# A change to a kernel

A Trainium2 kernel in raw Bass for eight cores. Each change is traced through the code before it is run; then its result is given, and at the end why.

## The inputs

From the reference program:

~~~python
kernel_name = 'mk_seq_postln_d1_jaxref_1024_d87385'
def setup_inputs(seed: int = 0):
    np.random.seed(seed)
    _w = jnp.asarray
    def _L0_attn_setup():
        import jax, jax.numpy as jnp
        import numpy as np
        SEQ_LEN = 2048
        DIM_EMB = 1024
        DIM_K = 1024
        DIM_V = 1024
        BATCH = 4
        key = jax.random.key(seed)
        kx, kq, kk, kv, ko = jax.random.split(key, 5)
        s = DIM_EMB ** (-0.5)
        return {'x': jax.random.normal(kx, (BATCH, SEQ_LEN, DIM_EMB), dtype=jnp.float32), 'Wq': jax.random.normal(kq, (DIM_EMB, DIM_K), dtype=jnp.float32) * s, 'Wk': jax.random.normal(kk, (DIM_EMB, DIM_K), dtype=jnp.float32) * s, 'Wv': jax.random.normal(kv, (DIM_EMB, DIM_V), dtype=jnp.float32) * s, 'Wo': jax.random.normal(ko, (DIM_V, DIM_V), dtype=jnp.float32) * DIM_V ** (-0.5)}
    _L0_attn_in = _L0_attn_setup()
    def _L0_ffn_setup():
        import jax, jax.numpy as jnp
        import numpy as np
        DIM = 1024
        HIDDEN = 3072
        SCALE = 1.0 / 127.0
        def _dequant(w_int, dtype):
            return w_int.astype(dtype) * jnp.asarray(SCALE, dtype)
        key = jax.random.key(seed)
        k_x, k_g, k_u, k_d = jax.random.split(key, 4)
        x = jax.random.normal(k_x, (4, 2048, DIM), dtype=jnp.float32)
        w_gate = jax.random.randint(k_g, (HIDDEN, DIM), -127, 128, dtype=jnp.int32)
        w_up = jax.random.randint(k_u, (HIDDEN, DIM), -127, 128, dtype=jnp.int32)
        w_down = jax.random.randint(k_d, (DIM, HIDDEN), -127, 128, dtype=jnp.int32)
        return {'x': x, 'w_gate': w_gate, 'w_up': w_up, 'w_down': w_down}
    _L0_ffn_in = _L0_ffn_setup()
    _d = {
        "L0_attn_x": _L0_attn_in["x"],
        "L0_attn_Wq": _L0_attn_in["Wq"],
        "L0_attn_Wk": _L0_attn_in["Wk"],
        "L0_attn_Wv": _L0_attn_in["Wv"],
        "L0_attn_Wo": _L0_attn_in["Wo"],
        "L0_ffn_w_gate": _L0_ffn_in["w_gate"],
        "L0_ffn_w_up": _L0_ffn_in["w_up"],
        "L0_ffn_w_down": _L0_ffn_in["w_down"],
    }
    _x0 = _d["L0_attn_x"]
    _d["L0_attn_x"] = jax.random.normal(jax.random.fold_in(jax.random.key(seed), 1), (16, 2048, 1024), dtype=_x0.dtype)
    del _x0
    return _d
~~~

## The kernel

This version passes the check below. Parts that the changes do not touch are left out, as marked.

~~~python
import numpy as np
import concourse.bass as bass
import concourse.mybir as mybir
from concourse.bass_utils import run_bass_kernel_spmd
F32 = mybir.dt.float32
BF16 = mybir.dt.bfloat16
I32 = mybir.dt.int32
AF = mybir.ActivationFunctionType
ALU = mybir.AluOpType
AX = mybir.AxisListType
P = 128
S = 2048
D = 1024
H = 3072
NT = S // P
ND = D // P
NH = H // P
NG = NT // 4
SEQ_PER_CORE = 2
N_CORES = 8
NU = SEQ_PER_CORE * NT
NB = SEQ_PER_CORE * NG
INV_SQRT_DK = 1.0 / 32.0
DEQ = 1.0 / 127.0
EPS = 1e-5
KB = 1024
NXR = 3
NXT = 6
NV = 18
NE = 3
LAG = 2
NTP = 4
NHP = NH // 2
NBLK = NU // 2
ITS = ([(hp, tp) for tp0 in (0, 2) for hp in (0, 1) for tp in (tp0, tp0 + 1)]
       + [(hp, tp) for hp in range(2, NHP) for tp in range(NTP)])
NIT = len(ITS)
G_MM = 14
G_DVE = 12
G_ACT = 6
D_MM = 7
D_DVE = 8
LEAD = 10
def q_index(G, m):
    return m if G == 0 else step_index(4 * (G - 1) + m // 2) + m % 2
def step_index(u):
    return 8 + 4 * min(u, NU - 4) + 2 * max(u - (NU - 4), 0)
def v_index(u, h):
    return step_index(u) + (2 if u < NU - 4 else 0) + h
def build_program():
    nc = bass.Bass("TRN2", target_bir_lowering=False)
    x_d = nc.dram_tensor("x", [SEQ_PER_CORE, S, D], F32, kind="ExternalInput")
    xt_d = nc.dram_tensor("xt", [SEQ_PER_CORE, NG, P, ND, 512], F32, kind="ExternalInput")
    wqt_d = nc.dram_tensor("wqt", [2, 4, P, 2, 512], F32, kind="ExternalInput")
    wkt_d = nc.dram_tensor("wkt", [2, 4, P, 2, 512], F32, kind="ExternalInput")
    wvt_d = nc.dram_tensor("wvt", [2, 4, P, 2, 512], F32, kind="ExternalInput")
    wo_d = nc.dram_tensor("wo", [2, 4, P, 2, 512], F32, kind="ExternalInput")
    wgu_d = nc.dram_tensor("wgu", [NH, P, 2, ND, P], I32, kind="ExternalInput")
    wdt_d = nc.dram_tensor("wdt", [12, P, 4, 512], I32, kind="ExternalInput")
    out_d = nc.dram_tensor("out", [SEQ_PER_CORE, S, D], F32, kind="ExternalOutput")
    y_dram = nc.dram_tensor("ydram", [SEQ_PER_CORE * S, D], F32, kind="Internal")
    ybf_dram = nc.dram_tensor("ybf", [SEQ_PER_CORE * S, D], BF16, kind="Internal")
    wdx_dram = nc.dram_tensor("wdx", [12, P, 7, 512], BF16, kind="Internal")
    h_dram = nc.dram_tensor("hdram", [NBLK, P, NH, 256], BF16, kind="Internal")
    PS = nc.alloc_psum_tensor("PS", [P, 4096], F32)
    avail = nc.sbuf_bytes_remaining - 1024
    backing = nc.alloc_sbuf_tensor("backing", [P, avail], mybir.dt.uint8)
    base = nc.lookup_mloc(backing).addr
    def at(name, off, shape, dtype):
        return nc.alloc_sbuf_tensor_at(name, list(shape), dtype, offset=base + off)
    def bank(k, width=512):
        return PS[:, k * 512:k * 512 + width]
    identb = at("identb", 0, [P, P], BF16)
# ... lines 74 to 76 left out
    ri = at("ri", 576, [P, 4], F32)
    mhalf = at("mhalf", 608, [P, 1], F32)
    stats = at("stats", 640, [P, 2, 2, 6], F32)
    mv = at("mv", 736, [P, 2, 2], F32)
    ve = at("ve", 768, [P, 2], F32)
    rstd = at("rstd", 800, [P, 2], F32)
    shift = at("shift", 832, [P, 2], F32)
    xr = [at(f"xr{i}", 2 * KB + 4 * KB * i, [P, D], F32) for i in range(NXR)]
    R = 14 * KB
    A = at("A", R, [P, ND, D], BF16)
    B = at("B", R + 16 * KB, [P, ND, D], BF16)
    wq = [at(f"wq{i}", R + 32 * KB + 8 * KB * i, [P, ND, 512], BF16) for i in range(2)]
    wk = [at(f"wk{i}", R + 130 * KB + 8 * KB * i, [P, ND, 512], BF16) for i in range(2)]
    wv = [at(f"wv{i}", R + 96 * KB + 8 * KB * i, [P, ND, 512], BF16) for i in range(2)]
    wo = [at(f"wo{i}", R + 112 * KB + 8 * KB * i, [P, ND, 512], BF16) for i in range(2)]
    xT = [at(f"xT{i}", R + 48 * KB + 8 * KB * i, [P, ND, 512], BF16) for i in range(NXT)]
    qT = [at(f"qT{i}", R + 32 * KB + 8 * KB * i, [P, ND, 512], BF16) for i in range(2)]
    V = [at(f"v{i}", R + (96 + 2 * i) * KB, [P, D], BF16) for i in range(NV)]
    E = [at(f"E{i}", o * KB, [P, S], BF16) for i, o in enumerate((146, 150, 154))]
    ET = [at(f"ET{i}", o * KB, [P, NT, P], BF16) for i, o in enumerate((158, 162, 166))]
    WA = [at(f"wa{i}", (14 + 14 * i) * KB, [P, 2, ND, P], BF16) for i in range(2)]
    WB = [at(f"wb{i}", (18 + 14 * i) * KB, [P, 2, ND, P], BF16) for i in range(2)]
    WS = [[at(f"ws{i}{j}", (22 + 14 * i + 2 * j) * KB, [P, 2, 4, P], BF16) for j in range(3)] for i in range(2)]
    ra = [at(f"ra{i}", o * KB, [P, ND, 512], BF16) for i, o in enumerate((170, 78, 198, 94))]
    rb = [at(f"rb{i}", o * KB, [P, ND, 512], BF16) for i, o in enumerate((178, 86, 102, 122))]
    ys = [[at(f"ys{i}{j}", o * KB, [P, 4, 512], BF16) for j, o in enumerate(of)]
          for i, of in enumerate(((186, 190, 194), (46, 50, 138), (110, 114, 118), (130, 134, 142)))]
    tmp = [at(f"tmp{i}", o * KB, [P, 512], F32) for i, o in enumerate([42, 44, 158, 160, *range(54, 70, 2)])]
    Tg, Cg, Tu, Cu, s12, s21 = [tmp[2 * i:2 * i + 2] for i in range(6)]
    wst = at("wst", 70 * KB, [P, 7, 512], BF16)
    hst = [at(f"hst{i}", o * KB, [P, 4, 2, 256], BF16) for i, o in enumerate((146, 154, 166))]
    def wd_comp(name, of):
        return [at(f"{name}{i}", o * KB, [P, 4, 512], BF16) for i, o in enumerate(of)]
    wd12 = wd_comp("wd12", (14, 18, 22))
    wd21 = wd_comp("wd21", (150, 162, 170))
    wds0 = wd_comp("wds0", (174, 178, 182))
    wd22 = wd_comp("wd22", (186, 190, 194))
    wd11 = wd_comp("wd11", (46, 50, 78))
    wds21 = wd_comp("wds21", (82, 86, 90))
    wds12 = wd_comp("wds12", (138, 102, 106))
    wd_all = (wd12, wd21, wds0, wd22, wd11, wds21, wds12)
    wd_place = (1, 2, 6, 3, 0, 5, 4)
    hb = [at(f"hb{i}", o * KB, [P, NH, 256], BF16) for i, o in enumerate((110, 122, 54))]
    hs = [[at(f"hs{i}{j}", o * KB, [P, 12, P], BF16) for j, o in enumerate(of)]
          for i, of in enumerate(((198, 201, 10), (134, 142, 146), (66, 69, 72)))]
    dT = [at(f"dT{i}", (42 + 2 * i) * KB, [P, 512], F32) for i in range(2)]
    xd = [at(f"xd{i}", o * KB, [P, D], F32) for i, o in enumerate((2, 6, 28, 32))]
    def sem(name):
        return nc.alloc_semaphore(name=name)
    wq_in = [[sem(f"wq_in{a}{i}") for i in range(4)] for a in range(2)]
    wk_in = [[sem(f"wk_in{a}{i}") for i in range(4)] for a in range(2)]
    wv_in = [[sem(f"wv_in{a}{i}") for i in range(4)] for a in range(2)]
    wo_in = [[sem(f"wo_in{a}{i}") for i in range(4)] for a in range(2)]
    xt_in = [sem(f"xt_in{i}") for i in range(NXT)]
    w_in = [sem(f"w_in{i}") for i in range(2)]
    wd_in = [sem(f"wd_in{i}") for i in range(7)]
    wst_in = sem("wst_in")
    wst_out = sem("wst_out")
    xr_in = [sem(f"xr_in{i}") for i in range(NXR)]
    yt_in = [sem(f"yt_in{i}") for i in range(NTP)]
    xd_in = [sem(f"xd_in{i}") for i in range(4)]
    hb_in = [sem(f"hb_in{i}") for i in range(3)]
# ... lines 139 to 147 left out
    pe_gu = sem("pe_gu")
    pe_dn = sem("pe_dn")
    act_wp = sem("act_wp")
    act_proj = sem("act_proj")
    act_exp = sem("act_exp")
    act_g = sem("act_g")
    act_d = sem("act_d")
    act_nrm = sem("act_nrm")
    dve_wp = sem("dve_wp")
    dve_nmax = sem("dve_nmax")
    dve_ri = sem("dve_ri")
    dve_res = sem("dve_res")
    dve_d = sem("dve_d")
    dve_st = sem("dve_st")
    dve_mv = sem("dve_mv")
    dve_nrm = sem("dve_nrm")
    dve_g = sem("dve_g")
    dve_w = sem("dve_w")
    dve_ws = sem("dve_ws")
    dve_yc = sem("dve_yc")
    dve_hs = sem("dve_hs")
    pool_const = sem("pool_const")
    pool_w = sem("pool_w")
    pool_yc = sem("pool_yc")
    pool_shift = sem("pool_shift")
    pool_ve = sem("pool_ve")
    pool_rstd = sem("pool_rstd")
    def y_stores(u):
        return 16 * (u // NXR + 1)
    def h_stores(it, sl):
        return 16 * ((it - sl) // 3 + 1)
    def pe_program(e):
        for p in range(2):
            lw, rw = (wq, wk) if p == 0 else (wv, wo)
            l_in, r_in = (wq_in, wk_in) if p == 0 else (wv_in, wo_in)
            for quad in range(4):
                a, b = divmod(quad, 2)
                first = (4 * p + quad) % 2 * 4
                for kc in range(ND):
# ... lines 187 to 189 left out
                    for i in range(4):
                        if kc == 0 and 4 * p + quad >= 2:
                            done = 2 * (4 * p + quad - 2) + i // 2 + 1
                            e.wait_ge(dve_wp if i % 2 else act_wp, done)
                        mm = e.matmul(bank(first + i), lw[a][:, kc, i * P:(i + 1) * P], rw[b][:, kc, :],
                                      start=kc == 0, stop=kc == ND - 1)
# ... lines 196 to 210 left out
        def project_v(u):
            c = (u % 4) * P
            for h in range(2):
                n = v_index(u, h)
                e.wait_ge(act_proj, n - 1)
                for dc in range(ND):
                    mm = e.matmul(bank(4 + (n + 1) % 2), xT[(u // 4) % NXT][:, dc, c:c + P],
                                  B[:, dc, h * 512:(h + 1) * 512], start=dc == 0, stop=dc == ND - 1)
                mm.then_inc(pe_proj, 1)
        def scores(u):
            s, t = divmod(u, NT)
            g, j = divmod(t, 4)
            q = qT[(u // 4) % 2]
            e.wait_ge(act_proj, q_index(u // 4, ND - 1) + 1)
            if u == 0:
                e.wait_ge(pool_const, 2)
            else:
                e.wait_ge(act_exp, u)
            for c in range(g + 1):
                w = 512 if c < g else (j + 1) * P
                for dc in range(ND):
                    mm = e.matmul(bank(c, w), q[:, dc, j * P:(j + 1) * P], xT[(4 * s + c) % NXT][:, dc, 0:w],
                                  start=dc == 0, stop=dc == ND - 1)
                    if c == g and dc == 0:
                        e.matmul(PS[:, c * 512 + j * P:c * 512 + (j + 1) * P], identb[:], maskb[:],
                                 start=False, stop=False)
            mm.then_inc(pe_sc, 1)
        def attend(u):
            s, t = divmod(u, NT)
            e.wait_ge(et_in[u % NE], 16 * (u // NE + 1))
            e.wait_ge(act_proj, v_index(u, 1) + 1)
            if u > 0:
                e.wait_ge(dve_res, u)
            for h in range(2):
                for k in range(t + 1):
                    mm = e.matmul(bank(6 + h), ET[u % NE][:, k, :], V[(s * NT + k) % NV][:, h * 512:(h + 1) * 512],
                                  start=k == 0, stop=k == t)
            mm.then_inc(pe_att, 1)
        for m in range(ND):
            project_q(0, m)
        for u in range(NU):
            if u // 4 + 1 < NB:
# ... lines 253 to 256 left out
            if u >= LAG:
                attend(u - LAG)
        for u in range(NU - LAG, NU):
            attend(u)
        def gate_up(it):
            hp, tp = ITS[it]
            b = hp % 2
            bk = [bank((6 * it + j) % 8) for j in range(6)]
            gp, gq, up, uq, gr, ur = bk
            M = it * G_DVE
            def product(out, w, y, start):
                for dc in range(4):
                    mm = e.matmul(out, w[:, dc, :], y[:, dc, :], start=start and dc == 0, stop=dc == 3,
                                  skip_group_check=not start)
                mm.then_inc(pe_gu, 1)
            def w_ready(n):
                if tp == 0 and hp < 2:
                    e.wait_ge(pool_w, 5 * hp + n)
                elif tp == 0:
                    e.wait_ge(dve_w, 5 * (hp - 2) + n)
            if tp == 0:
                e.wait_ge(w_in[b], 32 * (hp // 2 + 1))
            if hp == 0:
                if tp < 2:
                    e.wait_ge(dve_yc, tp + 1)
                else:
                    e.wait_ge(pool_yc, tp - 1)
            if it == 0:
                e.wait_ge(act_exp, NU)
                e.wait_ge(act_proj, v_index(NU - 1, 1) + 1)
            if it == 1:
                e.wait_ge(dve_res, NU)
            if it >= 2:
                e.wait_ge(dve_g, M - 2 * G_DVE + 10)
# ... lines 291 to 294 left out
            if it >= 1:
                e.wait_ge(dve_g, M - G_DVE + 7)
            product(up, WA[b][:, 1, 0:4], rb[tp][:, 0:4], True)
            if it >= 1:
                e.wait_ge(dve_g, M - G_DVE + 8)
            product(uq, WB[b][:, 1, 4:8], ra[tp][:, 4:8], True)
            if it >= 1:
                e.wait_ge(dve_g, M - G_DVE + 9)
            w_ready(1)
            product(gr, WS[b][0][:, 0], ys[tp][0], True)
            if it >= 1:
                e.wait_ge(dve_g, M - G_DVE + 11)
            product(ur, WS[b][0][:, 1], ys[tp][0], True)
# ... lines 308 to 327 left out
        def down(blk):
            p, q, r = [bank(3 * (blk % 2) + j) for j in range(3)]
            h, (h0, h1, h2) = hb[blk % 3], hs[blk % 3]
            M = blk * D_DVE
            def product(out, a, w, start):
                for hc in range(12):
                    if blk == 0 and hc % 4 == 0:
                        e.wait_ge(wd_in[wd_all.index(w)], 16 * (hc // 4 + 1))
                    mm = e.matmul(out, a[:, hc, :], w[hc // 4][:, hc % 4, :],
                                  start=start and hc == 0, stop=hc == 11,
                                  skip_group_check=not start)
                mm.then_inc(pe_dn, 1)
            e.wait_ge(hb_in[blk % 3], 16 * (blk // 3 + 1))
            if blk == 0:
                e.wait_ge(dve_g, (NIT - 2) * G_DVE + 10)
            elif blk == 1:
                e.wait_ge(dve_g, (NIT - 1) * G_DVE + 11)
            else:
                e.wait_ge(dve_d, M - 2 * D_DVE + 7)
            product(p, h[:, 0:12, 0:P], wd12, True)
            if blk == 0:
                e.wait_ge(dve_g, (NIT - 2) * G_DVE + 12)
            elif blk >= 2:
                e.wait_ge(dve_d, M - 2 * D_DVE + 8)
            product(q, h[:, 12:24, P:256], wd21, True)
            if blk == 0:
                e.wait_ge(dve_g, (NIT - 1) * G_DVE + 7)
            e.wait_ge(dve_hs, 5 * blk + 1)
            product(r, h0, wds0, True)
            e.wait_ge(act_d, blk + 1)
            e.wait_ge(dve_hs, 5 * blk + 2)
            product(p, h1, wd22, False)
            e.wait_ge(dve_d, M + 1)
            e.wait_ge(dve_hs, 5 * blk + 3)
            product(q, h2, wd11, False)
            e.wait_ge(dve_d, M + 5)
            e.wait_ge(dve_hs, 5 * blk + 4)
            product(p, h[:, 12:24, 0:P], wds21, False)
            e.wait_ge(dve_d, M + 6)
            e.wait_ge(dve_hs, 5 * blk + 5)
            product(q, h[:, 0:12, P:256], wds12, False)
        for it in range(NIT):
# ... lines 370 to 372 left out
    def act_program(e):
# ... lines 374 to 382 left out
        def evict(n, dst):
            e.wait_ge(pe_proj, n + 1)
            e.copy(dst, bank(4 + (n + 1) % 2)).then_inc(act_proj, 1)
        for m in range(ND):
            evict(q_index(0, m), qT[0][:, m, :])
        for u in range(NU):
            G = u // 4 + 1
# ... lines 390 to 401 left out
        for it in range(NIT):
            k = it % 2
            gp, gq, up, uq, gr, ur = [bank((6 * it + j) % 8) for j in range(6)]
            M = it * G_MM
            e.wait_ge(pe_gu, M + 1)
            e.copy(Tg[k][:], gp).then_inc(act_g, 1)
            e.wait_ge(pe_gu, M + 3)
            if it >= 2:
                e.wait_ge(dve_g, (it - 1) * G_DVE)
            e.copy(Tu[k][:], up).then_inc(act_g, 1)
            e.wait_ge(pe_gu, M + 7)
            e.activation(s12[k][:], gp, AF.Silu, scale=DEQ).then_inc(act_g, 1)
            e.wait_ge(pe_gu, M + 8)
            e.activation(s21[k][:], gq, AF.Silu, scale=DEQ).then_inc(act_g, 1)
            e.wait_ge(dve_g, it * G_DVE + 7)
            e.activation(gr, Cg[k][:], AF.Silu, scale=DEQ).then_inc(act_g, 1)
            e.wait_ge(dve_g, it * G_DVE + 8)
            e.activation(ur, Tg[k][:], AF.Silu, scale=DEQ).then_inc(act_g, 1)
        for blk in range(NBLK):
            e.wait_ge(pe_dn, blk * D_MM + 1)
            if blk >= 2:
                e.wait_ge(dve_d, (blk - 2) * D_DVE + 4)
            e.copy(dT[blk % 2][:], bank(3 * (blk % 2))).then_inc(act_d, 1)
            for v in (2 * blk, 2 * blk + 1):
                r = xd[v % 4]
                e.wait_ge(pool_shift, v + 1)
                e.activation(r[:], r[:], AF.Identity, bias=shift[:, v % 2:v % 2 + 1],
                             scale=rstd[:, v % 2:v % 2 + 1]).then_inc(act_nrm, 1)
    def dve_program(e):
        for p in range(2):
            dst = A if p == 0 else B
            for quad in range(4):
                a, b = divmod(quad, 2)
                for i in (1, 3):
                    k = 4 * (4 * p + quad) + i
                    e.wait_ge(pe_wp, k + 1)
                    e.tensor_scalar_mul(dst[:, a * 4 + i, b * 512:(b + 1) * 512], bank(k % 8),
                                        INV_SQRT_DK if p == 0 else 1.0).then_inc(dve_wp, 1)
        def row_stats(r, sl, h):
            return e.bn_stats(stats[:, sl, h, :], r[:, h * 512:(h + 1) * 512])
        def normalise(r, L):
            sl = L % 2
            e.wait_ge(dve_st, L + 1)
            if L >= 2:
                e.wait_ge(pool_ve, L - 1)
            e.bn_aggr(mv[:, sl, :], stats[:, sl, :, :].rearrange("p a c -> p (a c)")).then_inc(dve_mv, 1)
            e.wait_ge(pool_rstd, L + 1)
            e.tensor_scalar(r[:], r[:], mv[:, sl, 0:1], rstd[:, sl:sl + 1],
                            ALU.subtract, ALU.mult).then_inc(dve_nrm, 1)
        def attended(u):
            r = xr[u % NXR]
            q4 = u % 4
            e.wait_ge(act_exp, u + 1)
            e.reciprocal(ri[:, q4:q4 + 1], rs[:, q4:q4 + 1]).then_inc(dve_ri, 1)
            e.wait_ge(pe_att, u + 1)
            e.wait_ge(dve_ri, u + 1)
            e.wait_ge(xr_in[u % NXR], 16 * (u // NXR + 1))
            e.scalar_tensor_tensor(r[:], PS[:, 3072:4096], ri[:, q4:q4 + 1], r[:],
                                   ALU.mult, ALU.add).then_inc(dve_res, 1)
            e.wait_ge(dve_res, u + 1)
            row_stats(r, u % 2, 0)
            row_stats(r, u % 2, 1).then_inc(dve_st, 1)
            normalise(r, u)
        def y_sum(tp, op):
# ... lines 466 to 491 left out
        def gate_up(it):
            k = it % 2
            gp, gq, up, uq, gr, ur = [bank((6 * it + j) % 8) for j in range(6)]
            M = it * G_MM
            A0 = it * G_ACT
            M0 = it * G_DVE
            h = hst[it % 3]
            def two(ap):
                return ap.rearrange("p (a b) -> p a b", a=2)
            e.wait_ge(pe_gu, M + 2)
            e.wait_ge(act_g, A0 + 1)
            e.tensor_tensor(Tg[k][:], gq, Tg[k][:], ALU.add).then_inc(dve_g, 1)
            e.wait_ge(pe_gu, M + 4)
            e.wait_ge(act_g, A0 + 2)
            e.tensor_tensor(Tu[k][:], uq, Tu[k][:], ALU.add).then_inc(dve_g, 1)
            e.wait_ge(pe_gu, M + 5)
            e.wait_ge(dve_g, M0 + 1)
            e.tensor_tensor(Tg[k][:], gr, Tg[k][:], ALU.add).then_inc(dve_g, 1)
            e.wait_ge(pe_gu, M + 6)
            e.wait_ge(dve_g, M0 + 2)
            e.tensor_tensor(Tu[k][:], ur, Tu[k][:], ALU.add).then_inc(dve_g, 1)
            e.wait_ge(pe_gu, M + 9)
            e.wait_ge(act_g, A0 + 3)
            if it >= 3:
                e.wait_ge(h_out[it % 3], h_stores(it - 3, it % 3))
            e.tensor_tensor(h[:, 2:4, 0, :], two(up), two(s12[k][:]), ALU.mult).then_inc(dve_g, 1)
            e.wait_ge(pe_gu, M + 10)
            e.wait_ge(act_g, A0 + 4)
            e.tensor_tensor(h[:, 0:2, 1, :], two(uq), two(s21[k][:]), ALU.mult).then_inc(dve_g, 1)
            e.wait_ge(pe_gu, M + 11)
            e.wait_ge(dve_g, M0 + 3)
            e.tensor_tensor(Cg[k][:], Tg[k][:], gp, ALU.subtract).then_inc(dve_g, 1)
            e.wait_ge(pe_gu, M + 12)
            e.tensor_tensor(Tg[k][:], Tg[k][:], gq, ALU.subtract).then_inc(dve_g, 1)
            e.wait_ge(pe_gu, M + 13)
            e.wait_ge(dve_g, M0 + 4)
            e.tensor_tensor(Cu[k][:], Tu[k][:], up, ALU.subtract).then_inc(dve_g, 1)
            e.wait_ge(dve_g, M0 + 9)
            e.wait_ge(act_g, A0 + 5)
            e.tensor_tensor(h[:, 0:2, 0, :], two(Cu[k][:]), two(gr), ALU.mult).then_inc(dve_g, 1)
            e.wait_ge(pe_gu, M + 14)
            e.tensor_tensor(Tu[k][:], Tu[k][:], uq, ALU.subtract).then_inc(dve_g, 1)
            e.wait_ge(dve_g, M0 + 11)
            e.wait_ge(act_g, A0 + 6)
            e.tensor_tensor(h[:, 2:4, 1, :], two(Tu[k][:]), two(ur), ALU.mult).then_inc(dve_g, 1)
        def w_sum(hp, op):
            b = hp % 2
            a11, a12 = WA[b][:, :, 0:4, :], WA[b][:, :, 4:8, :]
            a21, a22 = WB[b][:, :, 0:4, :], WB[b][:, :, 4:8, :]
            if op == 0:
                e.wait_ge(w_in[b], 32 * (hp // 2 + 1))
                e.tensor_tensor(WS[b][0][:], a11, a22, ALU.add).then_inc(dve_w, 1)
            elif op == 1:
                e.tensor_tensor(WS[b][2][:], a11, a12, ALU.add).then_inc(dve_w, 1)
            elif op == 2:
                e.tensor_tensor(WS[b][1][:], a21, a22, ALU.add).then_inc(dve_w, 1)
            elif op == 3:
                e.tensor_tensor(a12, a22, a12, ALU.subtract).then_inc(dve_w, 1)
            else:
                e.tensor_tensor(a21, a11, a21, ALU.subtract).then_inc(dve_w, 1)
        def wd_sums(n):
            e.wait_ge(wst_in, 16 * (n + 1))
            e.tensor_tensor(wst[:, 4, :], wst[:, 0, :], wst[:, 1, :], ALU.add)
            e.tensor_tensor(wst[:, 5, :], wst[:, 2, :], wst[:, 3, :], ALU.add)
            e.tensor_tensor(wst[:, 6, :], wst[:, 0, :], wst[:, 3, :], ALU.add)
            e.tensor_tensor(wst[:, 1, :], wst[:, 1, :], wst[:, 3, :], ALU.subtract)
            e.tensor_tensor(wst[:, 2, :], wst[:, 2, :], wst[:, 0, :], ALU.subtract).then_inc(dve_ws, 1)
        for it in range(NIT):
            gate_up(it)
            hp, tp = divmod(it, NTP)
            if 1 <= hp <= NHP - 2 and tp >= 1:
                for op in ((0, 1), (2, 3), (4,))[tp - 1]:
                    w_sum(hp + 1, op)
            if 1 <= hp <= 6 and tp in (1, 3):
                wd_sums(2 * hp - 2 + tp // 2)
        def h_sums(blk, ops):
            h, (h0, h1, h2) = hb[blk % 3], hs[blk % 3]
            a11, a21, a12, a22 = h[:, 0:12, 0:P], h[:, 0:12, P:256], h[:, 12:24, 0:P], h[:, 12:24, P:256]
            for op in ops:
                if op == 0:
                    e.wait_ge(hb_in[blk % 3], 16 * (blk // 3 + 1))
                    if blk >= 3:
                        e.wait_ge(pe_dn, (blk - 3) * D_MM + 5)
                    e.tensor_tensor(h0[:], a11, a22, ALU.add).then_inc(dve_hs, 1)
                elif op == 1:
                    e.tensor_tensor(h1[:], a11, a12, ALU.add).then_inc(dve_hs, 1)
                elif op == 2:
                    e.tensor_tensor(h2[:], a21, a22, ALU.add).then_inc(dve_hs, 1)
                elif op == 3:
                    e.tensor_tensor(a12, a22, a12, ALU.subtract).then_inc(dve_hs, 1)
                else:
                    e.tensor_tensor(a21, a11, a21, ALU.subtract).then_inc(dve_hs, 1)
        def down(blk):
            p, q, r = [bank(3 * (blk % 2) + j) for j in range(3)]
            T = dT[blk % 2]
            K = DEQ * DEQ
            va, vb = 2 * blk, 2 * blk + 1
            xa, xb = xd[va % 4], xd[vb % 4]
            lo, hi = slice(0, 512), slice(512, 1024)
            M = blk * D_MM
            M0 = blk * D_DVE
            e.wait_ge(pe_dn, M + 2)
            e.wait_ge(act_d, blk + 1)
            e.tensor_tensor(T[:], q, T[:], ALU.add).then_inc(dve_d, 1)
            if blk + 1 < NBLK:
                h_sums(blk + 1, (0, 1))
            e.wait_ge(pe_dn, M + 3)
            e.wait_ge(dve_d, M0 + 1)
            e.tensor_tensor(T[:], r, T[:], ALU.add).then_inc(dve_d, 1)
            e.wait_ge(dve_d, M0 + 2)
            e.wait_ge(xd_in[va % 4], 16 * (va // 4 + 1))
            e.scalar_tensor_tensor(xa[:, lo], T[:], K, xa[:, lo], ALU.mult, ALU.add).then_inc(dve_d, 1)
            e.wait_ge(xd_in[vb % 4], 16 * (vb // 4 + 1))
            e.scalar_tensor_tensor(xb[:, hi], T[:], K, xb[:, hi], ALU.mult, ALU.add).then_inc(dve_d, 1)
            e.wait_ge(pe_dn, M + 4)
            e.scalar_tensor_tensor(xa[:, hi], p, K, xa[:, hi], ALU.mult, ALU.add).then_inc(dve_d, 1)
            e.wait_ge(pe_dn, M + 5)
            e.scalar_tensor_tensor(xb[:, lo], q, K, xb[:, lo], ALU.mult, ALU.add).then_inc(dve_d, 1)
            e.wait_ge(dve_d, M0 + 6)
            row_stats(xa, va % 2, 1)
            row_stats(xb, vb % 2, 0)
            e.wait_ge(pe_dn, M + 6)
            e.scalar_tensor_tensor(xa[:, lo], p, -K, xa[:, lo], ALU.mult, ALU.add).then_inc(dve_d, 1)
            e.wait_ge(dve_d, M0 + 7)
            row_stats(xa, va % 2, 0).then_inc(dve_st, 1)
            aggregate(va)
            e.wait_ge(pe_dn, M + 7)
            e.scalar_tensor_tensor(xb[:, hi], q, -K, xb[:, hi], ALU.mult, ALU.add).then_inc(dve_d, 1)
            e.wait_ge(dve_d, M0 + 8)
            row_stats(xb, vb % 2, 1).then_inc(dve_st, 1)
            aggregate(vb)
            if blk + 1 < NBLK:
                h_sums(blk + 1, (2, 3, 4))
        def aggregate(v):
            sl = v % 2
            e.wait_ge(dve_st, NU + v + 1)
            if v >= 2:
                e.wait_ge(pool_shift, v - 1)
            e.bn_aggr(mv[:, sl, :], stats[:, sl, :, :].rearrange("p a c -> p (a c)")).then_inc(dve_mv, 1)
        h_sums(0, range(5))
        for blk in range(NBLK):
            down(blk)
    def pool_program(e):
        def load_half(w, src, done, a):
            for i in range(4):
                e.dma_start(out=w[a][:, 2 * i:2 * i + 2, :], in_=src.ap()[a, i]).then_inc(done[a][i], 16)
# ... lines 638 to 643 left out
        load_half(wo, wo_d, wo_in, 0)
        load_half(wo, wo_d, wo_in, 1)
        load_half(wv, wvt_d, wv_in, 1)
        def load_xt(G):
            e.dma_start(out=xT[G % NXT][:], in_=xt_d.ap()[G // NG, G % NG]).then_inc(xt_in[G % NXT], 16)
        def load_w(hp):
            b = hp % 2
            e.dma_start(out=WA[b][:], in_=wgu_d.ap()[2 * hp]).then_inc(w_in[b], 16)
            e.dma_start(out=WB[b][:], in_=wgu_d.ap()[2 * hp + 1]).then_inc(w_in[b], 16)
        def w_sum(hp, op):
            b = hp % 2
            a11, a12 = WA[b][:, :, 0:4, :], WA[b][:, :, 4:8, :]
            a21, a22 = WB[b][:, :, 0:4, :], WB[b][:, :, 4:8, :]
            if op == 0:
                e.wait_ge(w_in[b], 32 * (hp // 2 + 1))
                e.tensor_tensor(WS[b][0][:], a11, a22, ALU.add).then_inc(pool_w, 1)
            elif op == 1:
                e.tensor_tensor(WS[b][2][:], a11, a12, ALU.add).then_inc(pool_w, 1)
            elif op == 2:
                e.tensor_tensor(WS[b][1][:], a21, a22, ALU.add).then_inc(pool_w, 1)
            elif op == 3:
                e.tensor_tensor(a12, a22, a12, ALU.subtract).then_inc(pool_w, 1)
            else:
                e.tensor_tensor(a21, a11, a21, ALU.subtract).then_inc(pool_w, 1)
        def y_sums(tp):
            a, b, (t0, t1, t2) = ra[tp], rb[tp], ys[tp]
            e.wait_ge(yt_in[tp], 128)
            e.tensor_tensor(t2[:], a[:, 4:8, :], b[:, 4:8, :], ALU.add)
            e.tensor_tensor(t0[:], a[:, 0:4, :], b[:, 4:8, :], ALU.add)
            e.tensor_tensor(t1[:], a[:, 0:4, :], b[:, 0:4, :], ALU.add)
            e.tensor_tensor(a[:, 4:8, :], a[:, 4:8, :], a[:, 0:4, :], ALU.subtract)
            e.tensor_tensor(b[:, 0:4, :], b[:, 0:4, :], b[:, 4:8, :], ALU.subtract).then_inc(pool_yc, 1)
        def load_wst(n):
            if n >= 1:
                e.wait_ge(wst_out, 16 * n)
            e.dma_start(out=wst[:, 0:4, :], in_=wdt_d.ap()[n]).then_inc(wst_in, 16)
            e.wait_ge(dve_ws, n + 1)
            e.dma_start(out=wdx_dram.ap()[n], in_=wst[:]).then_inc(wst_out, 16)
        for G in range(NG):
            load_xt(G)
        e.memset(mhalf[:], -0.5)
        e.memset(identb[:], 0.0)
        e.memset(maskb[:], 0.0).then_inc(pool_const, 1)
        e.wait_ge(pool_const, 1)
        e.affine_select(out=identb[:], in_=identb[:], compare_op=ALU.not_equal, fill=1.0, base=0,
                        pattern=[[-1, P]], channel_multiplier=1)
        e.affine_select(out=maskb[:], in_=maskb[:], compare_op=ALU.is_ge, fill=-1e30, base=0,
                        pattern=[[-1, P]], channel_multiplier=1).then_inc(pool_const, 1)
        def norm_scale(L):
            sl = L % 2
            e.wait_ge(dve_mv, L + 1)
            if L >= 2:
                e.wait_ge(dve_nrm, L - 1)
            e.tensor_scalar_add(ve[:, sl:sl + 1], mv[:, sl, 1:2], EPS).then_inc(pool_ve, 1)
            e.wait_ge(pool_ve, L + 1)
            e.tensor_tensor(rstd[:, sl:sl + 1], ve[:, sl:sl + 1], mhalf[:], ALU.pow).then_inc(pool_rstd, 1)
        def attended(u):
            norm_scale(u)
            e.wait_ge(dve_nrm, u + 1)
            e.dma_start(out=ybf_dram.ap()[u * P:(u + 1) * P, :], in_=xr[u % NXR][:]).then_inc(yb_out[u % NXR], 16)
        for u in range(NU):
            if u in (4, 6):
                load_xt(u // 2 + 2)
            if u in (NT, NT + 2):
                e.wait_ge(pe_sc, NT)
                load_xt(6 + (u - NT) // 2)
            if u == NU - 4:
# ... lines 711 to 714 left out
            if u >= NU - 3:
                for op in ((0, 1), (2, 3), (4,))[u - (NU - 3)]:
                    w_sum(0, op)
        e.wait_ge(pe_proj, v_index(NU - 1, 1) + 1)
        load_w(1)
        for u in range(NU - LAG, NU):
            attended(u)
        for op in range(5):
            w_sum(1, op)
        e.wait_ge(pe_att, NU)
        y_sums(2)
        y_sums(3)
        for hp in range(2, NHP):
            last = max(it for it in range(NIT) if ITS[it][0] == hp - 2)
            e.wait_ge(pe_gu, (last + 1) * G_MM)
            load_w(hp)
            if hp < 8:
                load_wst(2 * hp - 4)
                load_wst(2 * hp - 3)
        def norm_shift(v):
            sl = v % 2
            e.wait_ge(dve_mv, NU + v + 1)
            if v >= 2:
                e.wait_ge(act_nrm, v - 1)
            else:
                e.wait_ge(dve_nrm, NU)
            e.tensor_scalar_add(ve[:, sl:sl + 1], mv[:, sl, 1:2], EPS).then_inc(pool_ve, 1)
            e.wait_ge(pool_ve, NU + v + 1)
            e.tensor_tensor(rstd[:, sl:sl + 1], ve[:, sl:sl + 1], mhalf[:], ALU.pow).then_inc(pool_rstd, 1)
            e.wait_ge(pool_rstd, NU + v + 1)
            e.tensor_scalar(shift[:, sl:sl + 1], mv[:, sl, 0:1], rstd[:, sl:sl + 1], -1.0,
                            ALU.mult, ALU.mult).then_inc(pool_shift, 1)
        for v in range(NU):
            norm_shift(v)
    def sp_program(e):
        def load_x(u):
            if u >= NXR:
                e.wait_ge(y_out[u % NXR], y_stores(u - NXR))
                e.wait_ge(yb_out[u % NXR], y_stores(u - NXR))
            e.dma_start(out=xr[u % NXR][:], in_=x_d.ap()[u // NT, (u % NT) * P:(u % NT + 1) * P, :]
                        ).then_inc(xr_in[u % NXR], 16)
        def y_piece(r):
            tp, i = divmod(r, 8)
            dst = (rb if i >= 4 else ra)[tp]
            e.wait_ge(yb_out[r % NXR], y_stores(r))
            e.dma_start_transpose(dst[:, :, (i % 4) * P:(i % 4 + 1) * P],
                                  ybf_dram.ap()[r * P:(r + 1) * P, :]).then_inc(yt_in[tp], 16)
        def transpose(u):
            es = u % NE
            e.wait_ge(act_exp, u + 1)
            if u >= NE:
                e.wait_ge(pe_att, u - NE + 1)
            t = u % NT
            e.dma_start_transpose(ET[es][:, 0:t + 1, :], E[es][:, 0:(t + 1) * P]).then_inc(et_in[es], 16)
        def store_y(u):
            e.wait_ge(dve_nrm, u + 1)
            e.dma_start(out=y_dram.ap()[u * P:(u + 1) * P, :], in_=xr[u % NXR][:]).then_inc(y_out[u % NXR], 16)
# ... lines 772 to 788 left out
        def store_h(it):
            hp, tp = ITS[it]
            e.wait_ge(dve_g, (it + 1) * G_DVE)
            e.dma_start(out=h_dram.ap()[4 * tp:4 * tp + 4, :, 2 * hp:2 * hp + 2, :]
                        .rearrange("b p c t -> p b (c t)"),
                        in_=hst[it % 3][:].rearrange("p b c t -> p b (c t)")).then_inc(h_out[it % 3], 16)
        def load_h(blk):
            for sl in range(3):
                e.wait_ge(h_out[sl], h_stores(NIT - NTP + blk // 4, sl))
            if blk >= 3:
                e.wait_ge(pe_dn, (blk - 2) * D_MM)
            e.dma_start(out=hb[blk % 3][:], in_=h_dram.ap()[blk]).then_inc(hb_in[blk % 3], 16)
        def load_wd(k):
            c, n = divmod(k, 3)
            e.wait_ge(wst_out, 16 * 12)
            e.dma_start(out=wd_all[c][n][:], in_=wdx_dram.ap()[4 * n:4 * n + 4, :, wd_place[c], :]
                        .rearrange("h p d -> p h d")).then_inc(wd_in[c], 16)
        def load_y(v):
            if v < 4:
                for sl in range(NXR):
                    e.wait_ge(y_out[sl], y_stores(max(u for u in range(NU) if u % NXR == sl)))
                    e.wait_ge(yb_out[sl], y_stores(max(u for u in range(NU) if u % NXR == sl)))
            else:
                e.wait_ge(o_out[v % 4], 16 * (v // 4))
            e.dma_start(out=xd[v % 4][:], in_=y_dram.ap()[v * P:(v + 1) * P, :]).then_inc(xd_in[v % 4], 16)
        def store_out(v):
            e.wait_ge(act_nrm, v + 1)
            e.dma_start(out=out_d.ap()[v // NT, (v % NT) * P:(v % NT + 1) * P, :],
                        in_=xd[v % 4][:]).then_inc(o_out[v % 4], 16)
        for it in range(NIT):
            store_h(it)
            if it == NIT - 8:
                load_y(0)
                load_y(1)
            if it >= NIT - 5 and it < NIT - 1:
                e.wait_ge(pe_gu, (it + 1) * G_MM)
                for k in range(*((0, 5), (5, 12), (12, 19), (19, 21))[it - (NIT - 5)]):
                    load_wd(k)
            if it == NIT - 2:
                load_h(0)
        load_h(1)
        load_h(2)
        load_y(2)
        load_y(3)
        for blk in range(NBLK):
            store_out(2 * blk)
            store_out(2 * blk + 1)
# ... lines 836 to 840 left out
        for sl in range(4):
            e.wait_ge(o_out[sl], 16 * (NU // 4))
    with nc.Block() as block:
        block.tensor(pe_program)
# ... lines 845 to 849 left out
def halves(w):
    return np.ascontiguousarray(w.reshape(4, 2, P, 2, 512).transpose(3, 0, 2, 1, 4))
# ... lines 852 to 875 left out
~~~

## The check

Each version is built for the chip and then run in the instruction-level simulator with its race detector on. The run must end, and the outputs must be finite and agree with the reference within bounds. A version can fail by a data race, a semaphore race, a deadlock, NaN or inf, wrong values, a read of memory that it has not written, or a refusal by the build. The simulator fills memory that was never written with NaN and refuses most reads of bytes that still belong to an earlier tile. The race detector takes semaphore waits and drains, with what follows from them, as order. Queue order serves between TensorE's matmuls and transposes, except in the row-tile case below; on another engine it does not order a compute instruction's write after an earlier compute instruction's read, whatever the distance. It also counts as data races, when nothing orders them, two engines on one PSUM bank and 32-partition quadrant, reads included; two matmuls from different row tiles of one tiling mode into one bank and quadrant; and two Pool instructions in which different Q7 cores both read or both write the same 16 partitions, the cores being counted from each operand's start partition. A wait on an engine's compute instruction covers its earlier compute instructions. Most reads of SBUF or PSUM bytes last written under another tensor's name are refused, padding included.

## Change 1, to the kernel above

~~~diff
--- before.py
+++ after.py
@@ -81,6 +81,8 @@
     ve = at("ve", 768, [P, 2], F32)
     rstd = at("rstd", 800, [P, 2], F32)
     shift = at("shift", 832, [P, 2], F32)
+    std = at("std", 864, [P, 2], F32)
+    epsb = at("epsb", 896, [P, 1], F32)
     xr = [at(f"xr{i}", 2 * KB + 4 * KB * i, [P, D], F32) for i in range(NXR)]
     R = 14 * KB
     A = at("A", R, [P, ND, D], BF16)
@@ -94,9 +96,10 @@
     V = [at(f"v{i}", R + (96 + 2 * i) * KB, [P, D], BF16) for i in range(NV)]
     E = [at(f"E{i}", o * KB, [P, S], BF16) for i, o in enumerate((146, 150, 154))]
     ET = [at(f"ET{i}", o * KB, [P, NT, P], BF16) for i, o in enumerate((158, 162, 166))]
-    WA = [at(f"wa{i}", (14 + 14 * i) * KB, [P, 2, ND, P], BF16) for i in range(2)]
-    WB = [at(f"wb{i}", (18 + 14 * i) * KB, [P, 2, ND, P], BF16) for i in range(2)]
-    WS = [[at(f"ws{i}{j}", (22 + 14 * i + 2 * j) * KB, [P, 2, 4, P], BF16) for j in range(3)] for i in range(2)]
+    WA = [at(f"wa{i}", o * KB, [P, 2, ND, P], BF16) for i, o in enumerate((14, 28, 150))]
+    WB = [at(f"wb{i}", o * KB, [P, 2, ND, P], BF16) for i, o in enumerate((18, 32, 162))]
+    WS = [[at(f"ws{i}{j}", (o + 2 * j) * KB, [P, 2, 4, P], BF16) for j in range(3)]
+          for i, o in enumerate((22, 36, 70))]
     ra = [at(f"ra{i}", o * KB, [P, ND, 512], BF16) for i, o in enumerate((170, 78, 198, 94))]
     rb = [at(f"rb{i}", o * KB, [P, ND, 512], BF16) for i, o in enumerate((178, 86, 102, 122))]
     ys = [[at(f"ys{i}{j}", o * KB, [P, 4, 512], BF16) for j, o in enumerate(of)]
@@ -107,18 +110,18 @@
     hst = [at(f"hst{i}", o * KB, [P, 4, 2, 256], BF16) for i, o in enumerate((146, 154, 166))]
     def wd_comp(name, of):
         return [at(f"{name}{i}", o * KB, [P, 4, 512], BF16) for i, o in enumerate(of)]
-    wd12 = wd_comp("wd12", (14, 18, 22))
-    wd21 = wd_comp("wd21", (150, 162, 170))
-    wds0 = wd_comp("wds0", (174, 178, 182))
-    wd22 = wd_comp("wd22", (186, 190, 194))
-    wd11 = wd_comp("wd11", (46, 50, 78))
-    wds21 = wd_comp("wds21", (82, 86, 90))
-    wds12 = wd_comp("wds12", (138, 102, 106))
+    wd12 = wd_comp("wd12", (150, 162, 70))
+    wd21 = wd_comp("wd21", (74, 14, 18))
+    wds0 = wd_comp("wds0", (22, 182, 186))
+    wd22 = wd_comp("wd22", (190, 194, 78))
+    wd11 = wd_comp("wd11", (82, 86, 90))
+    wds21 = wd_comp("wds21", (46, 50, 138))
+    wds12 = wd_comp("wds12", (198, 202, 102))
     wd_all = (wd12, wd21, wds0, wd22, wd11, wds21, wds12)
     wd_place = (1, 2, 6, 3, 0, 5, 4)
-    hb = [at(f"hb{i}", o * KB, [P, NH, 256], BF16) for i, o in enumerate((110, 122, 54))]
+    hb = [at(f"hb{i}", o * KB, [P, NH, 256], BF16) for i, o in enumerate((170, 110, 54))]
     hs = [[at(f"hs{i}{j}", o * KB, [P, 12, P], BF16) for j, o in enumerate(of)]
-          for i, of in enumerate(((198, 201, 10), (134, 142, 146), (66, 69, 72)))]
+          for i, of in enumerate(((10, 106, 122), (134, 142, 146), (66, 125, 128)))]
     dT = [at(f"dT{i}", (42 + 2 * i) * KB, [P, 512], F32) for i in range(2)]
     xd = [at(f"xd{i}", o * KB, [P, D], F32) for i, o in enumerate((2, 6, 28, 32))]
     def sem(name):
@@ -128,8 +131,8 @@
     wv_in = [[sem(f"wv_in{a}{i}") for i in range(4)] for a in range(2)]
     wo_in = [[sem(f"wo_in{a}{i}") for i in range(4)] for a in range(2)]
     xt_in = [sem(f"xt_in{i}") for i in range(NXT)]
-    w_in = [sem(f"w_in{i}") for i in range(2)]
-    wd_in = [sem(f"wd_in{i}") for i in range(7)]
+    w_in = [sem(f"w_in{i}") for i in range(3)]
+    wd_in = [[sem(f"wd_in{i}{n}") for n in range(3)] for i in range(7)]
     wst_in = sem("wst_in")
     wst_out = sem("wst_out")
     xr_in = [sem(f"xr_in{i}") for i in range(NXR)]
@@ -153,6 +156,7 @@
     act_g = sem("act_g")
     act_d = sem("act_d")
     act_nrm = sem("act_nrm")
+    act_std = sem("act_std")
     dve_wp = sem("dve_wp")
     dve_nmax = sem("dve_nmax")
     dve_ri = sem("dve_ri")
@@ -169,9 +173,14 @@
     pool_const = sem("pool_const")
     pool_w = sem("pool_w")
     pool_yc = sem("pool_yc")
-    pool_shift = sem("pool_shift")
+    dve_rstd = sem("dve_rstd")
+    dve_shift = sem("dve_shift")
     pool_ve = sem("pool_ve")
     pool_rstd = sem("pool_rstd")
+    def w_buf(hp):
+        return 2 if hp == 2 else hp % 2
+    def w_loads(hp):
+        return 32 * (1 if hp <= 2 else (hp + 1) // 2 if hp % 2 else hp // 2)
     def y_stores(u):
         return 16 * (u // NXR + 1)
     def h_stores(it, sl):
@@ -239,11 +248,16 @@
             s, t = divmod(u, NT)
             e.wait_ge(et_in[u % NE], 16 * (u // NE + 1))
             e.wait_ge(act_proj, v_index(u, 1) + 1)
-            if u > 0:
+            if u == NU - 2:
+                e.wait_ge(act_proj, v_index(NU - 1, 1) + 1)
+            elif u == NU - 1:
+                e.wait_ge(dve_res, NU - 2)
+            elif u > 0:
                 e.wait_ge(dve_res, u)
+            b0 = 4 if u == NU - 2 else 6
             for h in range(2):
                 for k in range(t + 1):
-                    mm = e.matmul(bank(6 + h), ET[u % NE][:, k, :], V[(s * NT + k) % NV][:, h * 512:(h + 1) * 512],
+                    mm = e.matmul(bank(b0 + h), ET[u % NE][:, k, :], V[(s * NT + k) % NV][:, h * 512:(h + 1) * 512],
                                   start=k == 0, stop=k == t)
             mm.then_inc(pe_att, 1)
         for m in range(ND):
@@ -260,7 +274,7 @@
             attend(u)
         def gate_up(it):
             hp, tp = ITS[it]
-            b = hp % 2
+            b = w_buf(hp)
             bk = [bank((6 * it + j) % 8) for j in range(6)]
             gp, gq, up, uq, gr, ur = bk
             M = it * G_DVE
@@ -275,7 +289,7 @@
                 elif tp == 0:
                     e.wait_ge(dve_w, 5 * (hp - 2) + n)
             if tp == 0:
-                e.wait_ge(w_in[b], 32 * (hp // 2 + 1))
+                e.wait_ge(w_in[b], w_loads(hp))
             if hp == 0:
                 if tp < 2:
                     e.wait_ge(dve_yc, tp + 1)
@@ -298,6 +312,8 @@
             if it >= 1:
                 e.wait_ge(dve_g, M - G_DVE + 8)
             product(uq, WB[b][:, 1, 4:8], ra[tp][:, 4:8], True)
+            if it == 0:
+                e.wait_ge(dve_res, NU - 1)
             if it >= 1:
                 e.wait_ge(dve_g, M - G_DVE + 9)
             w_ready(1)
@@ -332,7 +348,7 @@
             def product(out, a, w, start):
                 for hc in range(12):
                     if blk == 0 and hc % 4 == 0:
-                        e.wait_ge(wd_in[wd_all.index(w)], 16 * (hc // 4 + 1))
+                        e.wait_ge(wd_in[wd_all.index(w)][hc // 4], 16)
                     mm = e.matmul(out, a[:, hc, :], w[hc // 4][:, hc % 4, :],
                                   start=start and hc == 0, stop=hc == 11,
                                   skip_group_check=not start)
@@ -424,7 +440,10 @@
             e.copy(dT[blk % 2][:], bank(3 * (blk % 2))).then_inc(act_d, 1)
             for v in (2 * blk, 2 * blk + 1):
                 r = xd[v % 4]
-                e.wait_ge(pool_shift, v + 1)
+                e.wait_ge(dve_mv, NU + v + 1)
+                e.activation(std[:, v % 2:v % 2 + 1], mv[:, v % 2, 1:2], AF.Sqrt, bias=epsb[:],
+                             scale=1.0).then_inc(act_std, 1)
+                e.wait_ge(dve_shift, v + 1)
                 e.activation(r[:], r[:], AF.Identity, bias=shift[:, v % 2:v % 2 + 1],
                              scale=rstd[:, v % 2:v % 2 + 1]).then_inc(act_nrm, 1)
     def dve_program(e):
@@ -456,7 +475,8 @@
             e.wait_ge(pe_att, u + 1)
             e.wait_ge(dve_ri, u + 1)
             e.wait_ge(xr_in[u % NXR], 16 * (u // NXR + 1))
-            e.scalar_tensor_tensor(r[:], PS[:, 3072:4096], ri[:, q4:q4 + 1], r[:],
+            pv = PS[:, 2048:3072] if u == NU - 2 else PS[:, 3072:4096]
+            e.scalar_tensor_tensor(r[:], pv, ri[:, q4:q4 + 1], r[:],
                                    ALU.mult, ALU.add).then_inc(dve_res, 1)
             e.wait_ge(dve_res, u + 1)
             row_stats(r, u % 2, 0)
@@ -535,11 +555,11 @@
             e.wait_ge(act_g, A0 + 6)
             e.tensor_tensor(h[:, 2:4, 1, :], two(Tu[k][:]), two(ur), ALU.mult).then_inc(dve_g, 1)
         def w_sum(hp, op):
-            b = hp % 2
+            b = w_buf(hp)
             a11, a12 = WA[b][:, :, 0:4, :], WA[b][:, :, 4:8, :]
             a21, a22 = WB[b][:, :, 0:4, :], WB[b][:, :, 4:8, :]
             if op == 0:
-                e.wait_ge(w_in[b], 32 * (hp // 2 + 1))
+                e.wait_ge(w_in[b], w_loads(hp))
                 e.tensor_tensor(WS[b][0][:], a11, a22, ALU.add).then_inc(dve_w, 1)
             elif op == 1:
                 e.tensor_tensor(WS[b][2][:], a11, a12, ALU.add).then_inc(dve_w, 1)
@@ -562,8 +582,8 @@
             if 1 <= hp <= NHP - 2 and tp >= 1:
                 for op in ((0, 1), (2, 3), (4,))[tp - 1]:
                     w_sum(hp + 1, op)
-            if 1 <= hp <= 6 and tp in (1, 3):
-                wd_sums(2 * hp - 2 + tp // 2)
+            if 3 <= hp <= 8 and tp in (1, 3):
+                wd_sums(2 * hp - 6 + tp // 2)
         def h_sums(blk, ops):
             h, (h0, h1, h2) = hb[blk % 3], hs[blk % 3]
             a11, a21, a12, a22 = h[:, 0:12, 0:P], h[:, 0:12, P:256], h[:, 12:24, 0:P], h[:, 12:24, P:256]
@@ -626,8 +646,13 @@
             sl = v % 2
             e.wait_ge(dve_st, NU + v + 1)
             if v >= 2:
-                e.wait_ge(pool_shift, v - 1)
+                e.wait_ge(act_nrm, v - 1)
             e.bn_aggr(mv[:, sl, :], stats[:, sl, :, :].rearrange("p a c -> p (a c)")).then_inc(dve_mv, 1)
+            e.wait_ge(act_std, v + 1)
+            e.reciprocal(rstd[:, sl:sl + 1], std[:, sl:sl + 1]).then_inc(dve_rstd, 1)
+            e.wait_ge(dve_rstd, v + 1)
+            e.tensor_scalar(shift[:, sl:sl + 1], mv[:, sl, 0:1], rstd[:, sl:sl + 1], -1.0,
+                            ALU.mult, ALU.mult).then_inc(dve_shift, 1)
         h_sums(0, range(5))
         for blk in range(NBLK):
             down(blk)
@@ -647,15 +672,15 @@
         def load_xt(G):
             e.dma_start(out=xT[G % NXT][:], in_=xt_d.ap()[G // NG, G % NG]).then_inc(xt_in[G % NXT], 16)
         def load_w(hp):
-            b = hp % 2
+            b = w_buf(hp)
             e.dma_start(out=WA[b][:], in_=wgu_d.ap()[2 * hp]).then_inc(w_in[b], 16)
             e.dma_start(out=WB[b][:], in_=wgu_d.ap()[2 * hp + 1]).then_inc(w_in[b], 16)
         def w_sum(hp, op):
-            b = hp % 2
+            b = w_buf(hp)
             a11, a12 = WA[b][:, :, 0:4, :], WA[b][:, :, 4:8, :]
             a21, a22 = WB[b][:, :, 0:4, :], WB[b][:, :, 4:8, :]
             if op == 0:
-                e.wait_ge(w_in[b], 32 * (hp // 2 + 1))
+                e.wait_ge(w_in[b], w_loads(hp))
                 e.tensor_tensor(WS[b][0][:], a11, a22, ALU.add).then_inc(pool_w, 1)
             elif op == 1:
                 e.tensor_tensor(WS[b][2][:], a11, a12, ALU.add).then_inc(pool_w, 1)
@@ -682,6 +707,7 @@
         for G in range(NG):
             load_xt(G)
         e.memset(mhalf[:], -0.5)
+        e.memset(epsb[:], EPS)
         e.memset(identb[:], 0.0)
         e.memset(maskb[:], 0.0).then_inc(pool_const, 1)
         e.wait_ge(pool_const, 1)
@@ -722,30 +748,16 @@
         for op in range(5):
             w_sum(1, op)
         e.wait_ge(pe_att, NU)
+        load_w(2)
         y_sums(2)
         y_sums(3)
-        for hp in range(2, NHP):
+        for hp in range(3, NHP):
             last = max(it for it in range(NIT) if ITS[it][0] == hp - 2)
             e.wait_ge(pe_gu, (last + 1) * G_MM)
             load_w(hp)
-            if hp < 8:
-                load_wst(2 * hp - 4)
-                load_wst(2 * hp - 3)
-        def norm_shift(v):
-            sl = v % 2
-            e.wait_ge(dve_mv, NU + v + 1)
-            if v >= 2:
-                e.wait_ge(act_nrm, v - 1)
-            else:
-                e.wait_ge(dve_nrm, NU)
-            e.tensor_scalar_add(ve[:, sl:sl + 1], mv[:, sl, 1:2], EPS).then_inc(pool_ve, 1)
-            e.wait_ge(pool_ve, NU + v + 1)
-            e.tensor_tensor(rstd[:, sl:sl + 1], ve[:, sl:sl + 1], mhalf[:], ALU.pow).then_inc(pool_rstd, 1)
-            e.wait_ge(pool_rstd, NU + v + 1)
-            e.tensor_scalar(shift[:, sl:sl + 1], mv[:, sl, 0:1], rstd[:, sl:sl + 1], -1.0,
-                            ALU.mult, ALU.mult).then_inc(pool_shift, 1)
-        for v in range(NU):
-            norm_shift(v)
+            if 4 <= hp < 10:
+                load_wst(2 * hp - 8)
+                load_wst(2 * hp - 7)
     def sp_program(e):
         def load_x(u):
             if u >= NXR:
@@ -802,7 +814,7 @@
             c, n = divmod(k, 3)
             e.wait_ge(wst_out, 16 * 12)
             e.dma_start(out=wd_all[c][n][:], in_=wdx_dram.ap()[4 * n:4 * n + 4, :, wd_place[c], :]
-                        .rearrange("h p d -> p h d")).then_inc(wd_in[c], 16)
+                        .rearrange("h p d -> p h d")).then_inc(wd_in[c][n], 16)
         def load_y(v):
             if v < 4:
                 for sl in range(NXR):
@@ -820,13 +832,26 @@
             if it == NIT - 8:
                 load_y(0)
                 load_y(1)
-            if it >= NIT - 5 and it < NIT - 1:
-                e.wait_ge(pe_gu, (it + 1) * G_MM)
-                for k in range(*((0, 5), (5, 12), (12, 19), (19, 21))[it - (NIT - 5)]):
+                for k in range(4):
+                    load_wd(k)
+            if it == NIT - 5:
+                e.wait_ge(pe_gu, (NIT - 4) * G_MM)
+                for k in range(4, 7):
+                    load_wd(k)
+            if it == NIT - 4:
+                e.wait_ge(pe_gu, (NIT - 3) * G_MM)
+                for k in range(7, 11):
+                    load_wd(k)
+                load_h(0)
+            if it == NIT - 3:
+                e.wait_ge(pe_gu, (NIT - 2) * G_MM)
+                for k in range(11, 18):
                     load_wd(k)
             if it == NIT - 2:
-                load_h(0)
-        load_h(1)
+                e.wait_ge(pe_gu, (NIT - 1) * G_MM)
+                for k in range(18, 21):
+                    load_wd(k)
+                load_h(1)
         load_h(2)
         load_y(2)
         load_y(3)
~~~

### Trace

**Step 1. Hunks in order.**
- New tiles `std` (864, 8 B) and `epsb` (896, 4 B).
- Third WA/WB/WS buffer at 150, 162, 70 KB.
- `wd*`, `hb`, `hs` moved.
- `w_in` has 3 entries; `wd_in` is 7 by 3.
- Semaphores `act_std`, `dve_rstd`, `dve_shift` added; `pool_shift` removed.
- `w_buf` and `w_loads` added.
- `attend(30)` goes to banks 4 and 5, with changed waits; DVE reads `PS[:, 2048:3072]`; PE `gate_up(0)` gains a `dve_res` wait.
- The down-phase norm moves from Pool to ACT `Sqrt` plus DVE `reciprocal` and `tensor_scalar`.
- `wd_sums` and `load_wst` run two hp later; `load_w(2)` runs earlier.
- SP issues `load_wd`, `load_h(0)` and `load_h(1)` at other points.

**Step 2. Weight counts.** Does `w_loads` match? Buffer 2 is loaded once, by hp 2: 32. Buffer 1: hp 1 is 32, hp 3 is `32*(4//2)` = 64, hp 11 is 192. Buffer 0: hp 0 is 32, hp 4 is `32*2` = 64, hp 10 is 160. These are the real load counts, since hp 2 no longer loads buffer 0.

**Step 3. Buffer 2 bytes.** `WA[2]` 150-154 lies on E1 and `WB[2]` 162-166 on ET1. `load_w(2)` follows `e.wait_ge(pe_att, NU)`. PE waited on `et_in` for every u, so the transposes out of E are finished, and the reads of ET are covered too. hst (146, 154, 166) and tmp (158-162) do not meet it. `WS[2]` 70-76 lies on xT1. DVE writes it at its 5 and 6, after `pe_gu` waits that cover all earlier matmuls. `w_sum(2)` at it 5 needs `w_in[2]` 32; that load waits on no gate-up product, so there is no cycle.

**Step 4. wst against WS[2].** wst is 70-77. The first `load_wst` is at hp=4, after `pe_gu` for hp 2's last iteration, 11, so the reads of `WS[2]` are over. Indices: hp 4 gives n=0,1 and hp 9 gives n=10,11. DVE at hp 3 tp 1 gives `2*3-6+0`=0, tp 3 gives 1, and hp 8 gives 10 and 11. The orders agree.

Can Pool block for ever on `dve_ws`? At hp 4 `load_w(4)` precedes `load_wst(0)`, so `w_sum(4)` at it 13 has its data and `wd_sums(0)` follows. Pool leaves n=1 after it 15, then loads hp 5, needed at it 17. The last, n=11, is at it 35. No cycle.

**Step 5. attend on banks 4 and 5.** `attend(30)` waits `act_proj` for `v_index(31,1)+1`, so the last eviction from banks 4 and 5 is done. `attend(31)` writes 6 and 7, last read by DVE for u=29; `dve_res >= NU-2` = 30 is exactly u=29 done. DVE columns 2048:3072 are banks 4 and 5. `gate_up(0)` uses banks 0-5, with gr=4 and ur=5; the wait `dve_res >= 31` stands before product gr and covers u=30. The first two products are left out, but the ACT/DVE counts M+1 and M+2 place gp and gq there. Iteration 1 uses 6 and 7 after `dve_res >= NU`.

**Step 6. load_wd at it 40.** k=0..3 go to 150, 162, 70, 74 (to 78). `wst_out >= 192` means every DMA out of wst has ended, and Pool had already waited past hp 2 on PE. Iteration 40 is after it 35, so SP does not stall the pipeline for ever. Nothing else uses 70-78, 150-154 or 162-166 at this time.

**Step 7. Later load_wd.**
- It 43: wait 44*14, hp 10 done. k=4..6 go to 14, 18, 22, all in buffer 0; hp 11 uses buffer 1.
- It 44: 45*14, (11,0) done. k=7..10 go to 182, 186, 190, 194; `hb[0]` is 170-182. These are exactly ra0, rb0, ys0.
- It 45: (11,1) done. k=11..17 go to 78, 82, 86, 90, 46, 50, 138: ra1, rb1, ys1.
- It 46: (11,2) done. k=18..20 go to 198, 202, 102, and `hb[1]` to 110-122: ra2, rb2 and ys2.

All 21 pieces are loaded, and PE waits each `wd_in[c][n]` at 16 once. Does any wd or hb overlap another in the down phase? 14-26, 46-54, 54-66 (hb2), 70-94, 102-106, 110-122, 138-142, 150-154, 162-166, 170-206: all disjoint.

**Step 8. h data.** `load_h(0)` at it 44 waits `h_stores(44, sl)`: 240 in each slot, i.e. iterations to 44, the last being (11,0). Blocks 0 to 3 belong to tp 0, so the data are complete. `load_h(1)` needs the same counts.

**Step 9. hs tiles.** hs0 is 10-13, 106-109, 122-125; hs1 is 134, 142, 146; hs2 is 66, 125, 128 to 131. Regions rb2, rb3 and ys3 are dead: DVE writes these after `gate_up(47)`, whose last `pe_gu` wait covers PE. The 10 KB bytes were xr2; `load_y(0)` waited `y_out` and `yb_out` before SP issued `load_h(0)`, and DVE waits `hb_in[0]`.

hs1's third tile at 146 lies on hst0, read by the store of it 45, and no wait on that store's `h_out` is seen before it. Does the earlier `load_h(1)` lose an order? It still follows `store_h(45)` on the SP queue, and the DMA page says that when a later descriptor completes on an engine, an earlier one has finished reading; both transfers span 128 partitions. That guarantee is independent of issuing it before `store_h(47)`, whose hst2 is not overwritten.

**Step 10. Down-phase norm.** ACT waits `dve_mv >= NU+v+1`, takes `Sqrt` of var + `epsb`, and increments `act_std`; DVE waits it, inverts, waits `dve_rstd`, then writes shift. ACT waits `dve_shift`.

Overwrites: `bn_aggr(v)` waits `act_nrm >= v-1`, so ACT has finished reading mv, rstd and shift of v-2. ACT's rewrite of std follows `dve_shift >= v-1`, which covers the reciprocal. For v<2, DVE's earlier reads are covered by its wait on the newer `dve_st`, and Pool's accesses by `pool_rstd`. The loss of Pool's `dve_nrm` wait does no harm, because Pool no longer writes there.

Cycle? ACT copies dT before waiting on `dve_mv`; DVE needs `act_d` before `aggregate`, and `act_nrm` only of the previous block. It moves.

**Step 11. Operands.** `epsb` is memset by Pool before the instruction that raises `pool_const` to 1; PE waits on 2 and ACT on PE, so its bytes precede Sqrt. The ScalarE page allows a `[128,1]` bias. Reciprocal and `tensor_scalar` read fp32 SBUF. 1/sqrt(var+eps) equals the former power, and Sqrt's error is tiny. Tiles 864-900 end below xr at 2 KB.

**Step 12. Weighing.** No fault stands. The riskiest access is hs1 on hst0 with `load_h(1)` moved, closed by `load_h(1)` still following `store_h(45)` and `e.wait_ge(hb_in[blk % 3], ...)`. Lines in `gate_up` left out are assumed only to use `b`. The forecast is a pass.

Verdict before the run: it passes the check (chance of passing: 82 in 100).

### Result

The version passed the check. It also gave the right result on a Trainium2 chip.

## Why change 1 passed

A near version failed with a data race:

~~~text
PsumBankConflict: PSUM bank conflict (core 0): PE WRITE(PS) and the earlier Activation READ(PS) both use PSUM bank 4, partitions 0-31, and nothing orders them: the earlier instruction is Activation instruction #175 and engine PE is only synchronized with Activation instructions through #173.
Prior Instruction I-8424 : ACT TensorCopy out=[dt.bfloat16@v13_90_set+512:[[1024, 128], [1, 512]]] in=[dt.float32@PS_set+2048:[[4096, 128], [1, 512]]]  update:S[act_proj]++1
[cut]
~~~

From that version to this one:

~~~diff
--- before.py
+++ after.py
@@ -133,5 +133,5 @@
     xt_in = [sem(f"xt_in{i}") for i in range(NXT)]
     w_in = [sem(f"w_in{i}") for i in range(3)]
-    wd_in = [sem(f"wd_in{i}") for i in range(7)]
+    wd_in = [[sem(f"wd_in{i}{n}") for n in range(3)] for i in range(7)]
     wst_in = sem("wst_in")
     wst_out = sem("wst_out")
@@ -249,7 +249,9 @@
             e.wait_ge(et_in[u % NE], 16 * (u // NE + 1))
             e.wait_ge(act_proj, v_index(u, 1) + 1)
-            if u == NU - 1:
+            if u == NU - 2:
+                e.wait_ge(act_proj, v_index(NU - 1, 1) + 1)
+            elif u == NU - 1:
                 e.wait_ge(dve_res, NU - 2)
-            elif 0 < u < NU - 2:
+            elif u > 0:
                 e.wait_ge(dve_res, u)
             b0 = 4 if u == NU - 2 else 6
@@ -347,5 +349,5 @@
                 for hc in range(12):
                     if blk == 0 and hc % 4 == 0:
-                        e.wait_ge(wd_in[wd_all.index(w)], 16 * (hc // 4 + 1))
+                        e.wait_ge(wd_in[wd_all.index(w)][hc // 4], 16)
                     mm = e.matmul(out, a[:, hc, :], w[hc // 4][:, hc % 4, :],
                                   start=start and hc == 0, stop=hc == 11,
@@ -813,5 +815,5 @@
             e.wait_ge(wst_out, 16 * 12)
             e.dma_start(out=wd_all[c][n][:], in_=wdx_dram.ap()[4 * n:4 * n + 4, :, wd_place[c], :]
-                        .rearrange("h p d -> p h d")).then_inc(wd_in[c], 16)
+                        .rearrange("h p d -> p h d")).then_inc(wd_in[c][n], 16)
         def load_y(v):
             if v < 4:
~~~

The easiest place to break was `attend(30)`, moved to banks 4 and 5 by `b0 = 4 if u == NU - 2 else 6`. ACT evicts the V projections from those same banks: `e.copy(dst, bank(4 + (n + 1) % 2))`. For u=31, `step_index(31)` is 8+112+6 = 126, so `v_index(31, 0)` = 126 is read from bank 5 and `v_index(31, 1)` = 127 from bank 4.

The general wait for u=30 asks only for `v_index(30, 1) + 1` = 126 counts, which leaves both of those evictions open. The added `e.wait_ge(act_proj, v_index(NU - 1, 1) + 1)` asks for 128 and covers both.

The near version's branches gave u=30 neither this wait nor another in its place. Its message names Activation #175 reading `PS_set+2048`, which is bank 4, into `v13`. Since 31 % 18 = 13 and the output offset is 512, that is eviction 127. PE was synchronised only through #173.

The rule comes from the check and the message: two engines on one bank and quadrant need an order, reads included. The PSUM page makes it a hardware error as well. In the kernel before the change `attend` used banks 6 and 7 only, so these evictions were never in its way.

On the other side, `e.wait_ge(dve_res, NU - 1)` holds product `gr` (bank 4) until DVE has read u=30.

The trace in hindsight. The forecast was right. Step 5 decided it: it closed the exact pair that the near version's message names, through the wait for 128 evictions. Step 12 ranked the `hs1` tile on `hst0` as riskiest, whereas the near run broke on bank 4. For that tile step 9 leaned on DMA read order on one queue, not on an `h_out` wait covering the store of iteration 45. The detector reported nothing there in this run; the chip run gave the right result, which does not show that the order always holds.

Step 5 rested on left-out lines for the first two products of `gate_up`, and step 12 on the assumption that the left-out lines of `gate_up` only use `b`. The result settles that the moved buffers, the counts and the new normalisation pass the check.

To carry over. When a matmul output moves to other PSUM banks, list every engine's last read or write of those banks and check that the wait count reaches it, not only the operands' producers. Check the next user of the banks in the same way.
